# A change to a kernel

A Trainium2 kernel in Tile for eight cores. Each change is traced through the code before it is run; then its result is given, and at the end why.

## The inputs

From the reference program:

~~~python
kernel_name = 'mk_seq_postln_d1_jaxref_r4_2cc779'
~~~

The reference program's inputs, by name, type and shape, before any split over the cores:

~~~text
L0_attn_hidden_states: bfloat16 [4, 1024, 256]
L0_attn_in_proj_w: bfloat16 [1024, 256]
L0_attn_conv_w: bfloat16 [512, 1, 4]
L0_attn_conv_b: bfloat16 [512]
L0_attn_x_proj_w: bfloat16 [48, 512]
L0_attn_dt_proj_w: bfloat16 [512, 16]
L0_attn_dt_proj_b: bfloat16 [512]
L0_attn_A_log: bfloat16 [512, 16]
L0_attn_D: bfloat16 [512]
L0_attn_out_proj_w: bfloat16 [256, 512]
L0_ffn_w1: bfloat16 [256, 1024]
L0_ffn_b1: bfloat16 [1024]
L0_ffn_w2: bfloat16 [1024, 256]
L0_ffn_b2: bfloat16 [256]
~~~

## The kernel

This version passes the check below.

~~~python
import math
from contextlib import ExitStack
import concourse.bass as bass
from concourse import mybir
from concourse.libnrt import (
    PhysicalAddress,
    get_dma_mask_from_physical,
    logical_to_physical_core_id,
)
from concourse.kernels.custom_comms.operand import DstId, remote_transfer
F32 = mybir.dt.float32
BF16 = mybir.dt.bfloat16
F32R = mybir.dt.float32r
ACT = mybir.ActivationFunctionType
ALU = mybir.AluOpType
POOL = mybir.EngineType.Pool
CHUNKS = [(0, 512), (512, 256), (768, 256)]
FRONT = [(0, 512), (512, 512)]
P = 128
N = 16
EPS = 1e-5
def input_shard_spec():
    ax = ("core_a", "core_b")
    return {
        "L0_attn_hidden_states": (ax, None, None),
        "L0_attn_dt_proj_w": ("hbm", None),
        "L0_attn_dt_proj_b": ("hbm",),
        "L0_attn_A_log": ("hbm", None),
        "L0_attn_D": ("hbm",),
    }
def kernel(tc, ins, outs):
    nc = tc.nc
    out = outs[0]
    hs = ins["L0_attn_hidden_states"]
    w_in = ins["L0_attn_in_proj_w"]
    w_xp = ins["L0_attn_x_proj_w"]
    w_conv = ins["L0_attn_conv_w"]
    b_conv = ins["L0_attn_conv_b"]
    w_out = ins["L0_attn_out_proj_w"]
    with ExitStack() as st:
        cp = st.enter_context(tc.sbuf_pool(name="const", bufs=1))
        wk = st.enter_context(tc.sbuf_pool(name="work", bufs=2))
        dp = st.enter_context(tc.tile_pool(name="scratch", bufs=1, space=bass.MemoryType.DRAM))
        ps = st.enter_context(tc.psum_pool(name="ps", bufs=2))
        yr = [cp.tile([P, 2, 2, L // 2], BF16, name=f"yr{c}") for c, (_, L) in enumerate(CHUNKS)]
        fin = [dp.tile([8, P, L // 256, 256], BF16, name=f"fin{c}") for c, (_, L) in enumerate(CHUNKS)]
        st.enter_context(tc.manual_schedule())
        def rows(ap, start, n):
            return ap[bass.ds(start, n), :].rearrange("(t p) m -> p t m", p=P)
        hsn = cp.tile([P, 8, 256], BF16, name="hsn")
        wi = cp.tile([P, 6, 256], BF16, name="wi")
        cw = cp.tile([P, 4, 4], BF16, name="cw")
        cb = cp.tile([P, 4], BF16, name="cb")
        xp = cp.tile([48, 512], BF16, name="xp")
        dtw = cp.tile([P, 2, 16], BF16, name="dtw")
        dtb = cp.tile([P, 2], BF16, name="dtb")
        alog = cp.tile([P, 2, N], BF16, name="alog")
        dd = cp.tile([P, 2], BF16, name="dd")
        wo = cp.tile([P, 2, 512], BF16, name="wo")
        w1 = cp.tile([P, 2, 1024], BF16, name="w1")
        w2 = cp.tile([P, 8, 256], BF16, name="w2")
        b1 = cp.tile([P, 1024], BF16, name="b1")
        b2 = cp.tile([P, 256], BF16, name="b2")
        hres = [cp.tile([P, L // 256, 256], BF16, name=f"hres{c}") for c, (_, L) in enumerate(CHUNKS)]
        def load_hs(j0, nb):
            nc.sync.dma_start(
                out=hsn[:, j0 : j0 + nb, :],
                in_=hs[0, j0 * P : (j0 + nb) * P, :].rearrange("(j p) m -> p j m", p=P),
            )
        cwf = w_conv[:, :, :].rearrange("d o k -> d (o k)")
        cbf = b_conv[:].rearrange("(d o) -> d o", o=1)
        load_hs(0, 4)
        nc.scalar.dma_start(out=wi[:, 0:2, :], in_=rows(w_in, 0, 256))
        nc.sync.dma_start(out=wi[:, 2:4, :], in_=rows(w_in, 256, 256))
        nc.sync.dma_start(out=alog[:], in_=ins["L0_attn_A_log"][:, :].rearrange("(t p) n -> p t n", p=P))
        nc.scalar.dma_start(out=cw[:], in_=cwf.rearrange("(t p) k -> p t k", p=P))
        nc.sync.dma_start(out=xp[:], in_=w_xp[:, :])
        nc.scalar.dma_start(out=cb[:].unsqueeze(2), in_=cbf.rearrange("(t p) k -> p t k", p=P))
        nc.sync.dma_start(out=dtw[:], in_=ins["L0_attn_dt_proj_w"][:, :].rearrange("(t p) r -> p t r", p=P))
        nc.sync.dma_start(out=dtb[:].unsqueeze(2), in_=ins["L0_attn_dt_proj_b"][:].rearrange("(t p o) -> p t o", p=P, o=1))
        load_hs(4, 4)
        nc.sync.dma_start(out=dd[:].unsqueeze(2), in_=ins["L0_attn_D"][:].rearrange("(t p o) -> p t o", p=P, o=1))
        h_sp = nc.sync.partition_id() % 2
        nc.sync.dma_start(out=wi[:, 4:6, :], in_=rows(w_in, 512 + h_sp * 256, 256))
        def load_late():
            nc.sync.dma_start(out=wo[:], in_=w_out[:, :].rearrange("(t p) d -> p t d", p=P))
            for c, (t0, L) in enumerate(CHUNKS):
                nc.sync.dma_start(
                    out=hres[c][:],
                    in_=hs[0, bass.ds(t0 + h_sp * (L // 2), L // 2), :].rearrange("(p j) m -> p j m", p=P),
                )
            nc.sync.dma_start(out=w1[:], in_=ins["L0_ffn_w1"][:, :].rearrange("(t p) w -> p t w", p=P))
            nc.sync.dma_start(out=b1[0:1, :], in_=ins["L0_ffn_b1"][:].rearrange("(o w) -> o w", o=1))
            nc.sync.dma_start(out=w2[:], in_=ins["L0_ffn_w2"][:, :].rearrange("(t p) m -> p t m", p=P))
            nc.sync.dma_start(out=b2[0:1, :], in_=ins["L0_ffn_b2"][:].rearrange("(o w) -> o w", o=1))
        ident = cp.tile([P, P], BF16, name="ident")
        nc.gpsimd.memset(ident[:], 1.0)
        nc.gpsimd.affine_select(
            out=ident[:], in_=ident[:], compare_op=ALU.is_equal, fill=0.0, base=0, pattern=[[-1, P]], channel_multiplier=1
        )
        ones = cp.tile([P, P], BF16, name="ones")
        mhalf = cp.tile([P, 2], F32, name="mhalf")
        nc.gpsimd.memset(mhalf[:], -0.5)
        warm = cp.tile([1, 8], F32, name="warm")
        nc.gpsimd.memset(warm[:], 0.5)
        def table(func):
            w = wk.tile([1, 8], F32, name="warmo", bufs=1)
            nc.scalar.activation(out=w[:], in_=warm[:], func=func)
        def diag(out_ap, vec_ap, k):
            nc.gpsimd.affine_select(
                out=out_ap,
                in_=vec_ap.unsqueeze(2).to_broadcast([P, k, P]),
                compare_op=ALU.is_equal,
                fill=0.0,
                base=0,
                pattern=[[0, k], [-1, P]],
                channel_multiplier=1,
            )
        V, A, G = nc.vector, nc.scalar, nc.gpsimd
        NDA = 8
        da_buf = [cp.tile([P, 1024], F32, name=f"da{i}") for i in range(NDA)]
        for t in da_buf:
            nc.gpsimd.memset(t[:].rearrange("p (g l) -> p g l", l=256)[:, :, 0:1], 0.0)
        xs = cp.tile([P, 4, 1024 + 3], F32R, name="xs")
        nc.gpsimd.memset(xs[:, :, 0:3].bitcast(F32), 0.0)
        xpT = cp.tile([P, 4, 64], F32R, name="xpT")
        nc.gpsimd.memset(xpT[:, :, 16:32].bitcast(F32), 0.0)
        dcw = cp.tile([P, 16, P], F32R, name="dcw")
        diag(dcw[:, 4:8, :], cw[:, 1, :], 4)
        cwf32 = cp.tile([P, 4], F32, name="cwf32")
        nc.gpsimd.tensor_copy(out=cwf32[:], in_=cw[:, 0, :])
        cbf32 = cp.tile([P, 4], F32, name="cbf32")
        nc.gpsimd.tensor_copy(out=cbf32[:], in_=cb[:])
        diag(dcw[:, 8:16, :], cw[:, 2:4, :].rearrange("p t k -> p (t k)"), 8)
        aneg = cp.tile([P, 2, N], F32, name="aneg")
        dtb2 = cp.tile([P, 2], F32, name="dtb2")
        nc.gpsimd.tensor_scalar(out=dtb2[:], in0=dtb[:], scalar1=2.0, scalar2=None, op0=ALU.mult)
        dgd = cp.tile([P, 2, P], F32R, name="dgd")
        diag(dgd[:], dd[:], 2)
        diag(dcw[:, 0:4, :], cw[:, 0, :], 4)
        def mm_tile(shape, dt=F32):
            return ps.tile(shape, dt, name="mm", tag="mm", bufs=2)
        def big_tile(shape, dt=F32):
            return ps.tile(shape, dt, name="b", tag="b", bufs=2)
        def y_tile(d, shape, dt=F32):
            return ps.tile(shape, dt, name=f"y{d}", tag=f"y{d}", bufs=1)
        zero = cp.tile([P, P], BF16, name="zero")
        nc.vector.memset(zero[:], 0.0)
        nc.vector.memset(ones[:], 1.0)
        nc.vector.memset(b1[:], 0.0)
        nc.vector.memset(b2[:], 0.0)
        own_v = nc.vector.partition_id() % 2 * 2
        wsrc = zero[:, 0:P]
        wp = y_tile(0, [P, P])
        for _ in range(24):
            nc.tensor.matmul(wp[:], lhsT=wsrc, rhs=wsrc, start=True, stop=True)
        def fill(n, tile_fn):
            t = tile_fn([P, P])
            for _ in range(n):
                nc.tensor.matmul(t[:], lhsT=wsrc, rhs=wsrc, start=True, stop=True)
        def copy(eng, out, in_):
            if eng is nc.scalar:
                eng.copy(out=out, in_=in_)
            else:
                eng.tensor_copy(out=out, in_=in_)
        nc.scalar.activation(out=aneg[:], in_=alog[:], func=ACT.Exp)
        nc.gpsimd.tensor_scalar(out=aneg[:], in0=aneg[:], scalar1=-1.0, scalar2=None, op0=ALU.mult)
        hsT = cp.tile([P, 2, 1024], BF16, name="hsT")
        wiT = cp.tile([P, 2, 768], BF16, name="wiT")
        u = cp.tile([P, 4, 1024], F32R, name="u")
        sz = cp.tile([P, 2, 1024], BF16, name="sz")
        dtwT = cp.tile([16, 2, P], F32R, name="dtwT")
        delta = cp.tile([P, 2, 1024], F32, name="delta")
        duT = cp.tile([P, 8, 256], BF16, name="duT")
        bT = cp.tile([P, 8, N], BF16, name="bT")
        cdram = dp.tile([N, 1024], BF16, name="cdram")
        cbc = [cp.tile([P, N, L], BF16, name=f"cbc{L}") for L in (512, 256)]
        cbc.append(cbc[0][:].rearrange("p n (h l) -> p (n h) l", h=2)[:, 0:N, :])
        def t_hs(j0, nb, tile_fn, eng):
            if eng is not None:
                pts = [mm_tile([P, nb * P], BF16), big_tile([P, nb * P], BF16)]
                for m in range(2):
                    for j in range(nb):
                        nc.tensor.transpose(pts[m][:, j * P : (j + 1) * P], hsn[:, j0 + j, m * P : (m + 1) * P], ident[:])
                for m in range(2):
                    copy((A, V)[m], hsT[:, m, j0 * P : (j0 + nb) * P], pts[m][:])
                return
            pt = tile_fn([P, 2, nb * P], BF16)
            for m in range(2):
                for j in range(nb):
                    nc.tensor.transpose(pt[:, m, j * P : (j + 1) * P], hsn[:, j0 + j, m * P : (m + 1) * P], ident[:])
            return lambda e: copy(e, hsT[:, :, j0 * P : (j0 + nb) * P], pt[:])
        def t_wi(i0, eng):
            pt = mm_tile([P, 2, 256], BF16)
            for m in range(2):
                for i in range(2):
                    nc.tensor.transpose(pt[:, m, i * P : (i + 1) * P], wi[:, i0 + i, m * P : (m + 1) * P], ident[:])
            if eng is None:
                return lambda e: copy(e, wiT[:, :, i0 * P : (i0 + 2) * P], pt[:])
            copy(eng, wiT[:, :, i0 * P : (i0 + 2) * P], pt[:])
        def x_mm(pt, i, t0, L):
            for m in range(2):
                nc.tensor.matmul(pt, lhsT=wiT[:, m, i * P : (i + 1) * P], rhs=hsT[:, m, t0 : t0 + L], start=(m == 0), stop=(m == 1))
        def xpair(k, t0, L, eng):
            pt = mm_tile([P, 2, L])
            for i in range(2):
                for m in range(2):
                    nc.tensor.matmul(
                        pt[:, i, :], lhsT=wiT[:, m, (2 * k + i) * P : (2 * k + i + 1) * P], rhs=hsT[:, m, t0 : t0 + L],
                        start=(m == 0 and i == 0), stop=(m == 1), skip_group_check=True,
                    )
            copy(eng, xs[:, 2 * k : 2 * k + 2, 3 + t0 : 3 + t0 + L], pt[:])
        def zpair(t0, L):
            pt = mm_tile([P, 2, L])
            for i in range(2):
                for m in range(2):
                    nc.tensor.matmul(
                        pt[:, i, :], lhsT=wiT[:, m, (4 + i) * P : (5 + i) * P], rhs=hsT[:, m, t0 : t0 + L],
                        start=(m == 0 and i == 0), stop=(m == 1), skip_group_check=True,
                    )
            nc.scalar.activation(out=sz[:, :, t0 : t0 + L], in_=pt[:], func=ACT.Silu)
        pending = []
        def x_part(i, t0, L, tile_fn, eng, later=False):
            pt = tile_fn([P, L])
            x_mm(pt[:], i, t0, L)
            pending.append((eng, xs[:, i, 3 + t0 : 3 + t0 + L], pt))
            if not later:
                evac()
        def evac():
            eng, dst, pt = pending.pop(0)
            copy(eng, dst, pt[:])
        def conv_mm(pt, i, t0, L):
            for k in range(4):
                nc.tensor.matmul(pt, lhsT=dcw[:, i * 4 + k, :], rhs=xs[:, i, t0 + k : t0 + k + L], start=(k == 0), stop=(k == 3))
        def conv_act(pt, i, t0, L):
            nc.scalar.activation(out=u[:, i, t0 : t0 + L], in_=pt, func=ACT.Silu, bias=cbf32[:, i : i + 1], scale=1.0)
        def conv(i, t0, L, tile_fn=mm_tile):
            pt = tile_fn([P, L])
            conv_mm(pt[:], i, t0, L)
            conv_act(pt[:], i, t0, L)
        def conv_raw(i, t0, L):
            pt = mm_tile([P, L])
            conv_mm(pt[:], i, t0, L)
            nc.scalar.activation(out=u[:, i, t0 : t0 + L], in_=pt[:], func=ACT.Identity, bias=cbf32[:, i : i + 1])
        def silu_u(t0, L):
            nc.scalar.activation(out=u[:, :, t0 : t0 + L], in_=u[:, :, t0 : t0 + L].bitcast(F32), func=ACT.Silu)
        def z_raw(i, t0, L):
            pt = mm_tile([P, L])
            for m in range(2):
                nc.tensor.matmul(pt[:], lhsT=wiT[:, m, (4 + i) * P : (5 + i) * P], rhs=hsT[:, m, t0 : t0 + L], start=(m == 0), stop=(m == 1))
            nc.scalar.copy(out=sz[:, i, t0 : t0 + L], in_=pt[:])
        def silu_z(t0, L):
            nc.scalar.activation(out=sz[:, :, t0 : t0 + L], in_=sz[:, :, t0 : t0 + L], func=ACT.Silu)
        def z_part(i, t0, L):
            pt = mm_tile([P, L])
            for m in range(2):
                nc.tensor.matmul(pt[:], lhsT=wiT[:, m, (4 + i) * P : (5 + i) * P], rhs=hsT[:, m, t0 : t0 + L], start=(m == 0), stop=(m == 1))
            nc.scalar.activation(out=sz[:, i, t0 : t0 + L], in_=pt[:], func=ACT.Silu)
        xd_t = {}
        xdb_t = {}
        bt_p = {}
        dut_p = {}
        du_t = {}
        def xdbl(c, eng):
            t0, L = FRONT[c]
            pd = mm_tile([64, L])
            for k in range(4):
                nc.tensor.matmul(pd[:], lhsT=xpT[:, k, :], rhs=u[:, k, t0 : t0 + L], start=(k == 0), stop=(k == 3))
            xd = wk.tile([64, 512], BF16, name="xd", bufs=1)
            xdt = wk.tile([16, 512], F32R, name="xdt", bufs=1)
            copy(eng, xdt[:, 0:L], pd[0:16, :])
            xdb_t[c] = (pd, xd)
            xd_t[c] = xdt
        def xd_part(c, eng):
            t0, L = FRONT[c]
            pd, xd = xdb_t[c]
            copy(eng, xd[32:64, 0:L], pd[32:64, :])
            nc.sync.dma_start(out=cdram[:, t0 : t0 + L], in_=xd[48:64, 0:L])
            for k in range(3):
                if t0 <= CHUNKS[k][0] < t0 + L and k < 2:
                    load_cbc(k)
        def load_cbc(k):
            t0, L = CHUNKS[k]
            for q in range(4):
                nc.sync.dma_start(
                    out=cbc[k][:, q * 4 : (q + 1) * 4, :],
                    in_=cdram[q * 4 : (q + 1) * 4, t0 : t0 + L].partition_broadcast(P),
                )
        def bt_part(c, tile_fn=mm_tile):
            t0, L = FRONT[c]
            j0, nb = t0 // P, L // P
            pb = tile_fn([P, nb, N], BF16)
            for j in range(nb):
                nc.tensor.transpose(pb[:, j, :], xdb_t[c][1][32:48, j * P : (j + 1) * P], ident[32:48, 32:48])
            bt_p[c] = pb
        def bt_evac(c, eng):
            t0, L = FRONT[c]
            j0, nb = t0 // P, L // P
            copy(eng, bT[:, j0 : j0 + nb, :], bt_p[c][:])
        def dt_part(c, d):
            t0, L = FRONT[c]
            pv = mm_tile([P, L])
            nc.tensor.matmul(pv[:], lhsT=dtwT[:, d, :], rhs=xd_t[c][:, 0:L], start=True, stop=True)
            nc.scalar.activation(out=delta[:, d, t0 : t0 + L], in_=pv[:], func=ACT.Softplus, bias=dtb2[:, d : d + 1])
        def du_part(c, d):
            t0, L = FRONT[c]
            if d == 0:
                du_t[c] = wk.tile([P, 2, 512], BF16, name="du", bufs=1)
            nc.vector.tensor_tensor(
                out=du_t[c][:, d, 0:L], in0=delta[:, d, t0 : t0 + L], in1=u[:, bass.ds(own_v + d, 1), t0 : t0 + L].bitcast(F32).rearrange("p o l -> p (o l)"), op=ALU.mult
            )
        def dut_part(c, d):
            t0, L = FRONT[c]
            j0, nb = t0 // P, L // P
            pt = mm_tile([P, nb, P], BF16)
            for j in range(nb):
                nc.tensor.transpose(pt[:, j, :], du_t[c][:, d, j * P : (j + 1) * P], ident[:])
            dut_p[c, d] = pt
        def dut_evac(c, d, eng=V):
            t0, L = FRONT[c]
            j0, nb = t0 // P, L // P
            copy(eng, duT[:, j0 : j0 + nb, d * P : (d + 1) * P], dut_p[c, d][:])
        RING = 12
        ring = cp.tile([P, RING, 1024], BF16, name="ring")
        slots = []
        first = []
        for c, (_, L) in enumerate(CHUNKS):
            first.append(len(slots))
            for q in range(N * L // 1024):
                for d in range(2):
                    slots.append((c, q, d))
        NS = len(slots)
        da_t, db_t, b_t, pr_t, carry_t, a0_t, y_t = {}, {}, {}, {}, {}, {}, {}
        def EXP(s):
            if s >= NS:
                return
            c, q, d = slots[s]
            t0, L = CHUNKS[c]
            g = 1024 // L
            da = da_buf[s % NDA]
            da = da[:].rearrange("p (g l) -> p g l", l=L)
            da_t[s] = da
            for j in range(g):
                n = q * g + j
                nc.scalar.activation(out=da[:, j, 1:L], in_=delta[:, d, t0 + 1 : t0 + L], func=ACT.Exp, scale=aneg[:, d, n : n + 1])
        def DB(s):
            if s >= NS:
                return
            c, q, d = slots[s]
            if d:
                return
            t0, L = CHUNKS[c]
            j0, nb, g = t0 // P, L // P, 1024 // L
            db = wk.tile([P, g, nb, P], BF16, name="db", tag="db", bufs=3)
            nc.gpsimd.affine_select(
                out=db[:].rearrange("p g j t -> p (g j) t"),
                in_=bT[:, j0 : j0 + nb, q * g : (q + 1) * g].rearrange("p j g -> p g j").unsqueeze(3).to_broadcast([P, g, nb, P]),
                compare_op=ALU.is_equal, fill=0.0, base=0,
                pattern=[[0, g], [0, nb], [-1, P]], channel_multiplier=1,
            )
            db_t[c, q] = db
        def A0(c):
            t0, _ = CHUNKS[c]
            a0 = wk.tile([P, 2, N], F32, name="a0")
            carry_t[c] = wk.tile([P, 2, N], BF16, name="carry")
            a0_t[c] = a0
            for d in range(2):
                nc.scalar.activation(out=a0[:, d, :], in_=aneg[:, d, :], func=ACT.Exp, scale=delta[:, d, t0 : t0 + 1])
        def CARRY(c, k, eng=G):
            Lp = CHUNKS[c - 1][1]
            g = 1024 // Lp
            w = 8 // g
            r0 = (first[c - 1] + k * w) % RING
            last = ring[:, r0 : r0 + w, :].rearrange("p (q d) (j l) -> p d q j l", d=2, l=Lp)[:, :, :, :, Lp - 1]
            eng.tensor_tensor(
                out=carry_t[c][:, :, k * 4 : (k + 1) * 4].rearrange("p d (q j) -> p d q j", j=g),
                in0=a0_t[c][:, :, k * 4 : (k + 1) * 4].rearrange("p d (q j) -> p d q j", j=g),
                in1=last,
                op=ALU.mult,
            )
        def BMM(s):
            if s >= NS:
                return
            c, q, d = slots[s]
            t0, L = CHUNKS[c]
            j0, nb, g = t0 // P, L // P, 1024 // L
            b = big_tile([P, 1024])
            b_t[s] = b
            for j in range(g):
                for k in range(nb):
                    col = j * L + k * P
                    nc.tensor.matmul(
                        b[:, col : col + P], lhsT=duT[:, j0 + k, d * P : (d + 1) * P], rhs=db_t[c, q][:, j, k, :],
                        start=(col % 512 == 0), stop=(c == 0 and (col + P) % 512 == 0), skip_group_check=True,
                    )
            if c > 0:
                per = 512 // L
                bv = b[:].rearrange("p (j l) -> p j l", l=L)
                n0 = q * g
                for bk in range(2):
                    nc.tensor.matmul(
                        bv[:, bk * per : (bk + 1) * per, 0], lhsT=ident[:], rhs=carry_t[c][:, d, n0 + bk * per : n0 + (bk + 1) * per],
                        start=False, stop=True, skip_group_check=True,
                    )
        def hview(s):
            return ring[:, s % RING, :]
        def SCAN(s):
            da = da_t[s].rearrange("p g l -> p (g l)")
            parts = ((0, 512), (512, 1024)) if s == 0 else ((0, 1024),)
            for i, j in parts:
                nc.vector.tensor_tensor_scan(
                    out=hview(s)[:, i:j], data0=da[:, i:j], data1=b_t[s][:, i:j], initial=0.0, op0=ALU.mult, op1=ALU.add
                )
            if first[1] - NDA <= s < first[1]:
                nc.vector.memset(da_buf[s % NDA][:].rearrange("p (g l) -> p g l", l=512)[:, :, 256:257], 0.0)
        def CM(s, eng):
            c, q, d = slots[s]
            L = CHUNKS[c][1]
            g = 1024 // L
            pr = wk.tile([P, g, L], BF16, name="pr", tag="pr", bufs=3)
            pr_t[s] = pr
            eng.tensor_tensor(
                out=pr[:].rearrange("p g l -> p (g l)"), in0=hview(s), in1=cbc[c][:, q * g : (q + 1) * g, :].rearrange("p g l -> p (g l)"), op=ALU.mult
            )
        def YS(s):
            c, q, d = slots[s]
            t0, L = CHUNKS[c]
            g = 1024 // L
            joint = L == 256
            if q == 0 and (d == 0 or not joint):
                if joint:
                    y = y_tile(0 if c == 1 else 1, [P, 2, L])
                    y_t[c, 0], y_t[c, 1] = y[:, 0, :], y[:, 1, :]
                    y_t[c] = y
                else:
                    y_t[c, d] = y_tile(d, [P, L])[:]
            y = y_t[c, d]
            if "own" not in hold:
                hold["own"] = nc.tensor.partition_id() % 2 * 2
            own_t = hold["own"]
            if q == 0:
                nc.tensor.matmul(
                    y, lhsT=dgd[:, d, :], rhs=u[:, bass.ds(own_t + d, 1), t0 : t0 + L].rearrange("p o l -> p (o l)"), start=(d == 0 or not joint), stop=False, skip_group_check=True
                )
            for k in range(WARM.get(s, 0)):
                nc.tensor.matmul(y[:, 0:P], lhsT=wsrc, rhs=wsrc, start=False, stop=False, skip_group_check=True)
            for j in range(g):
                nc.tensor.matmul(
                    y, lhsT=ident[:], rhs=pr_t[s][:, j, :], start=False, stop=(q == N // g - 1 and j == g - 1), skip_group_check=True
                )
        hold = {}
        def t_hs_start():
            hold["hs"] = t_hs(4, 4, mm_tile, None)
        def t_wi_start():
            hold["wi"] = t_wi(4, None)
        L0 = CHUNKS[0][1]
        t_wi(0, V)
        t_hs(0, 4, mm_tile, V)
        t_wi(2, V)
        table(ACT.Silu)
        def b_tile(shape, dt=F32):
            return big_tile(shape, dt)
        def y0_tile(shape, dt=F32):
            return y_tile(0, shape, dt)
        def y1_tile(shape, dt=F32):
            return y_tile(1, shape, dt)
        wt = y0_tile([P, 448], BF16)
        xpp = wt[:, 0:192].rearrange("p (k c) -> p k c", k=4)
        dtp = wt[0:16, 192:448].rearrange("p (k c) -> p k c", k=2)
        for k in range(4):
            nc.tensor.transpose(xpp[:, k, :], xp[:, k * P : (k + 1) * P], ident[0:48, 0:48])
        for k in range(2):
            nc.tensor.transpose(dtp[:, k, :], dtw[:, k, :], ident[:])
        nc.vector.tensor_copy(out=xpT[:, :, 0:16], in_=xpp[:, :, 0:16])
        nc.vector.tensor_copy(out=xpT[:, :, 32:64], in_=xpp[:, :, 16:48])
        nc.vector.tensor_copy(out=dtwT[:], in_=dtp)
        x0 = mm_tile([P, L0])
        x_mm(x0[:], 0, 0, L0)
        x_part(1, 0, L0, b_tile, V)
        xc0 = delta[:, 0, 0:L0]
        nc.scalar.activation(out=xc0, in_=x0[:], func=ACT.Identity, scale=cwf32[:, 3:4], bias=cbf32[:, 0:1])
        x_part(2, 0, L0, y0_tile, A)
        x_part(3, 0, L0, y1_tile, A)
        for k in (2, 1, 0):
            o = 3 - k
            nc.vector.scalar_tensor_tensor(
                out=xc0[:, o:], in0=x0[:, 0 : L0 - o], scalar=cwf32[:, k : k + 1], in1=xc0[:, o:], op0=ALU.mult, op1=ALU.add
            )
        nc.vector.tensor_copy(out=xs[:, 0, L0 : L0 + 3], in_=x0[:, L0 - 3 : L0])
        conv(1, 0, L0, b_tile)
        nc.scalar.activation(out=u[:, 0, 0:L0], in_=xc0, func=ACT.Silu)
        conv(2, 0, L0, b_tile)
        conv(3, 0, L0, y0_tile)
        table(ACT.Softplus)
        xdbl(0, V)
        xd_part(0, V)
        fill(9, y0_tile)
        dt_part(0, 0)
        dt_part(0, 1)
        table(ACT.Exp)
        bt_part(0, y1_tile)
        fill(20, y0_tile)
        bt_evac(0, V)
        DB(0)
        DB(2)
        du_part(0, 0)
        dut_part(0, 0)
        dut_evac(0, 0)
        EXP(0)
        BMM(0)
        du_part(0, 1)
        dut_part(0, 1)
        dut_evac(0, 1, A)
        t_hs_start()
        BMM(1)
        fill(8, y0_tile)
        EXP(1)
        EXP(2)
        woT = cp.tile([P, 4, 256], BF16, name="woT")
        def t_wo(k):
            pt = mm_tile([P, 2, 256], BF16)
            for kk in range(2):
                for m in range(2):
                    kt = k * 2 + kk
                    nc.tensor.transpose(pt[:, kk, m * P : (m + 1) * P], wo[:, m, kt * P : (kt + 1) * P], ident[:])
            nc.scalar.copy(out=woT[:, 2 * k : 2 * k + 2, :], in_=pt[:])
        eps_t = cp.tile([P, 1], F32, name="eps_t")
        nc.gpsimd.memset(eps_t[:], EPS)
        def ln_stats(src, key, fast):
            J = src.shape[1]
            stats = wk.tile([P, 2, 6], F32, name="stats")
            mv = wk.tile([P, 2, 2], F32, name="mv", bufs=4)
            rstd = wk.tile([P, 2], F32, name="rstd", bufs=4)
            for j in range(J):
                nc.vector.bn_stats(out=stats[:, j, :], in_=src[:, j, :])
            for j in range(J):
                nc.vector.bn_aggr(out=mv[:, j, :], in_=stats[:, j, :])
            if fast:
                nc.scalar.activation(out=rstd[:, 0:J], in_=mv[:, 0:J, 1], func=ACT.Sqrt, bias=eps_t[:])
                nc.vector.reciprocal(out=rstd[:, 0:J], in_=rstd[:, 0:J])
            else:
                nc.vector.tensor_scalar(out=rstd[:, 0:J], in0=mv[:, 0:J, 1], scalar1=EPS, scalar2=None, op0=ALU.add)
                nc.gpsimd.tensor_tensor(out=rstd[:, 0:J], in0=rstd[:, 0:J], in1=mhalf[:, 0:J], op=ALU.pow)
            ln_t[key] = (src, rstd, mv)
        def ln_apply(key, dst, fast):
            src, rstd, mv = ln_t[key]
            J = src.shape[1]
            if fast:
                for j in range(J):
                    nc.vector.tensor_scalar(
                        out=dst[:, j, :], in0=src[:, j, :], scalar1=mv[:, j, 0:1], scalar2=rstd[:, j : j + 1], op0=ALU.subtract, op1=ALU.mult
                    )
                return
            nb = wk.tile([P, 2], F32, name="nb", bufs=4)
            nc.vector.scalar_tensor_tensor(out=nb[:, 0:J], in0=mv[:, 0:J, 0], scalar=-1.0, in1=rstd[:, 0:J], op0=ALU.mult, op1=ALU.mult)
            for j in range(J):
                nc.scalar.activation(out=dst[:, j, :], in_=src[:, j, :], func=ACT.Identity, scale=rstd[:, j : j + 1], bias=nb[:, j : j + 1])
        ln_t = {}
        cc = st.enter_context(
            tc.collective(replica_groups=[list(range(8))], shared_outs=[t[:] for t in yr] + [t[:] for t in fin], sems=2 * len(CHUNKS))
        )
        def arms(engines=(POOL,)):
            for arm in tc.SwitchCoreId(engines, n=512):
                base = arm.logical - arm.logical % 8
                yield arm, arm.logical % 8, lambda r: logical_to_physical_core_id(base + r, arm.node_id_4, trn_type="TRN2")
        def pick(mask, n):
            es = [e for e in range(16) if mask >> e & 1]
            return es[:n]
        yg_t, fo_t, x1_t, x1T_t, hT_t, po_t = {}, {}, {}, {}, {}, {}
        def YG(c):
            t0, L = CHUNKS[c]
            H = L // 2
            yg = wk.tile([P, 2, 2, H], BF16, name="yg", tag=f"yg{c}", bufs=1)
            yg_t[c] = yg
            if c in y_t:
                nc.vector.tensor_tensor(
                    out=yg[:].rearrange("p s d l -> p d s l"), in0=y_t[c][:].rearrange("p d (s l) -> p d s l", s=2),
                    in1=sz[:, :, t0 : t0 + L].rearrange("p d (s l) -> p d s l", s=2), op=ALU.mult,
                )
        def YGD(c, d):
            t0, L = CHUNKS[c]
            nc.vector.tensor_tensor(
                out=yg_t[c][:, :, d, :], in0=y_t[c, d].rearrange("p (s l) -> p s l", s=2),
                in1=sz[:, d, t0 : t0 + L].rearrange("p (s l) -> p s l", s=2), op=ALU.mult,
            )
        def SEND(c):
            for arm, r, phys in arms():
                me = arm.pa.phys
                tr = []
                taken = 0
                for s in range(2):
                    dst = phys((r & ~1) + s)
                    es = pick(get_dma_mask_from_physical(me, dst) & ~taken, 8)
                    mask = sum(1 << e for e in es)
                    taken |= mask
                    pa = PhysicalAddress.from_phys(dst)
                    tr.append(
                        remote_transfer(
                            dst_ids=[DstId(rid=pa.rid, pnc=pa.pnc)], dma_engine_mask=mask, remote_sem=cc.sems[c].sem,
                            src=yg_t[c][:, s, :, :], dst=yr[c][:, r & 1, :, :],
                        )
                    )
                cc.remote_dma_fused(tr)
            cc.wait_inc(cc.sems[c], 16, acquire=[yr[c][:]])
        def NT(c):
            return CHUNKS[c][1] // 256
        def T1(c, tile_fn=mm_tile):
            nt = NT(c)
            fo_t[c] = wk.tile([P, nt, 256], BF16, name="fo", tag=f"fo{c}", bufs=1)
            po = tile_fn([P, nt, 256])
            for j in range(nt):
                nc.tensor.matmul(po[:, j, :], lhsT=ident[:], rhs=hres[c][:, j, :], start=(j == 0), stop=False, skip_group_check=True)
                for k in range(4):
                    lhs = yr[c][:, k // 2, k % 2, :].rearrange("p (t j) -> p j t", j=nt)[:, j, :]
                    nc.tensor.matmul(
                        po[:, j, :], lhsT=lhs, rhs=woT[:, k, :], start=False, stop=(k == 3 and j == nt - 1), skip_group_check=True
                    )
            po_t[c, 0] = po
        def ST(c, k, fast=False):
            ln_stats(po_t[c, k][:], (c, k), fast)
        def AP1(c, fast=False):
            x1 = wk.tile([P, 2, 256], BF16, name="x1")
            x1_t[c] = x1
            ln_apply((c, 0), x1[:], fast)
        def T2(c, tile_fn=mm_tile):
            nt = NT(c)
            pt = tile_fn([P, nt, 2, P], BF16)
            for j in range(nt):
                for m in range(2):
                    nc.tensor.transpose(pt[:, j, m, :], x1_t[c][:, j, m * P : (m + 1) * P], ident[:])
            x1T = wk.tile([P, 2, 2, P], BF16, name="x1T", bufs=1)
            x1T_t[c] = x1T
            nc.scalar.copy(out=x1T[:, 0:nt], in_=pt[:])
        def AP2(c, fast=False):
            ln_apply((c, 1), fo_t[c][:], fast)
        ph_t = {}
        def T3b(c, j, q, tile_fn=mm_tile):
            ph = tile_fn([P, 4, P])
            ph_t[c, j, q] = ph
            for w in range(4):
                wt = q * 4 + w
                nc.tensor.matmul(
                    ph[:, w, :], lhsT=b1[:, wt * P : (wt + 1) * P], rhs=ones[:], start=(w == 0), stop=False, skip_group_check=True
                )
        def T3m(c, j, q, eng):
            if q == 0:
                hT_t[c, j] = wk.tile([P, 8, P], BF16, name="hT")
            hT = hT_t[c, j]
            ph = ph_t[c, j, q]
            for w in range(4):
                wt = q * 4 + w
                for m in range(2):
                    nc.tensor.matmul(
                        ph[:, w, :], lhsT=w1[:, m, wt * P : (wt + 1) * P], rhs=x1T_t[c][:, j, m, :],
                        start=False, stop=(w == 3 and m == 1), skip_group_check=True,
                    )
            if eng is nc.scalar:
                nc.scalar.activation(out=hT[:, 4 * q : 4 * q + 4, :], in_=ph[:], func=ACT.Relu)
            else:
                nc.vector.tensor_scalar(out=hT[:, 4 * q : 4 * q + 4, :], in0=ph[:], scalar1=0.0, scalar2=None, op0=ALU.max)
        def T3(c, j, q, eng):
            T3b(c, j, q)
            T3m(c, j, q, eng)
        def T4(c, j, tile_fn=mm_tile):
            if j == 0:
                po_t[c, 1] = tile_fn([P, NT(c), 256])
            pf = po_t[c, 1][:, j, :]
            last = NT(c) - 1
            nc.tensor.matmul(pf, lhsT=ones[:], rhs=b2[:], start=(j == 0), stop=False, skip_group_check=True)
            nc.tensor.matmul(pf, lhsT=ident[:], rhs=x1_t[c][:, j, :], start=False, stop=False, skip_group_check=True)
            for w in range(8):
                nc.tensor.matmul(pf, lhsT=hT_t[c, j][:, w, :], rhs=w2[:, w, :], start=False, stop=(w == 7 and j == last), skip_group_check=True)
        def T5(c):
            t0, L = CHUNKS[c]
            H = L // 2
            fo = fo_t[c]
            fs = cc.sems[len(CHUNKS) + c]
            for arm, r, phys in arms((POOL, mybir.EngineType.SP)):
                me = arm.pa.phys
                es = pick(get_dma_mask_from_physical(me, phys(0)), 8)
                pa = PhysicalAddress.from_phys(phys(0))
                cc.remote_dma_fused(
                    [
                        remote_transfer(
                            dst_ids=[DstId(rid=pa.rid, pnc=pa.pnc)], dma_engine_mask=sum(1 << e for e in es),
                            remote_sem=fs.sem, src=fo[:].rearrange("p j m -> p (j m)"), dst=fin[c][r, :, :, :].rearrange("p j m -> p (j m)"),
                        )
                    ]
                )
                if r == 0:
                    cc.wait_inc(fs, 64, acquire=[fin[c][:]])
                    nc.sync.dma_start(
                        out=out[:, t0 : t0 + L, :].rearrange("b (x t) m -> b x (t m)", x=16),
                        in_=fin[c][:].rearrange("(b h) p j m -> b (h p j m)", h=2).rearrange("b (x f) -> b x f", x=16),
                    )
        f1, f2 = first[1], first[2]
        F1 = FRONT[1]
        DVE_CM = {4, 11, 14, 19, 24, 29, 31}
        WARM = {s: 7 for s in range(NS)}
        for s in range(8):
            WARM[s] = 0
        for s in range(24, 29):
            WARM[s] = 2
        pre = {
            13: [lambda: CARRY(1, 1)],
            15: [lambda: CARRY(1, 2)],
            17: [lambda: CARRY(1, 3)],
            19: [lambda: CARRY(2, 0)],
            21: [lambda: CARRY(2, 1)],
            23: [lambda: CARRY(2, 2)],
            26: [lambda: CARRY(2, 3)],
        }
        post = {
            0: [lambda: hold["hs"](V), lambda: EXP(3)],
            1: [lambda: x_part(0, *F1, mm_tile, A), lambda: x_part(1, *F1, mm_tile, V), lambda: EXP(4), load_late],
            2: [lambda: x_part(2, *F1, mm_tile, A), lambda: x_part(3, *F1, mm_tile, V), lambda: EXP(5), lambda: EXP(6)],
            3: [t_wi_start, lambda: EXP(7), lambda: conv_raw(0, *F1)],
            4: [lambda: hold["wi"](V), lambda: EXP(8), lambda: conv_raw(1, *F1)],
            5: [lambda: EXP(9), lambda: conv_raw(2, *F1)],
            6: [lambda: EXP(10), lambda: conv_raw(3, *F1)],
            7: [lambda: EXP(11), lambda: table(ACT.Silu), lambda: z_part(0, *FRONT[0]), lambda: z_part(1, *FRONT[0])],
            8: [lambda: z_part(0, *F1), lambda: silu_u(*F1), lambda: z_part(1, *F1), lambda: table(ACT.Softplus)],
            9: [lambda: xdbl(1, A)],
            10: [lambda: xd_part(1, V), lambda: dt_part(1, 0), lambda: dt_part(1, 1), lambda: bt_part(1), lambda: A0(1), lambda: EXP(12)],
            11: [lambda: bt_evac(1, V), lambda: CARRY(1, 0, V), lambda: EXP(13), lambda: A0(2), lambda: du_part(1, 0), lambda: EXP(14)],
            12: [lambda: dut_part(1, 0), lambda: du_part(1, 1), lambda: EXP(15), lambda: EXP(16)],
            13: [lambda: dut_evac(1, 0), lambda: dut_part(1, 1), lambda: EXP(17), lambda: EXP(18)],
            14: [lambda: dut_evac(1, 1), lambda: EXP(19)],
            15: [lambda: t_wo(0)],
            16: [lambda: t_wo(1)],
            17: [lambda: YG(0), lambda: YGD(0, 0), lambda: load_cbc(2)],
            18: [lambda: YGD(0, 1), lambda: SEND(0)],
            19: [lambda: T1(0)],
            20: [lambda: ST(0, 0)],
            21: [lambda: AP1(0)],
            22: [lambda: T2(0)],
            23: [lambda: T3(0, 0, 0, A)],
            24: [lambda: T3(0, 0, 1, A)],
            25: [lambda: T3(0, 1, 0, A)],
            26: [lambda: T3(0, 1, 1, A), lambda: YG(1), lambda: SEND(1)],
            27: [lambda: T4(0, 0, y0_tile), lambda: T1(1)],
            28: [lambda: T4(0, 1), lambda: ST(1, 0), lambda: table(ACT.Sqrt)],
            29: [lambda: AP1(1), lambda: ST(0, 1)],
            30: [lambda: T2(1), lambda: T3(1, 0, 0, A), lambda: AP2(0), lambda: T5(0)],
            31: [lambda: YS(NS - 2), lambda: T3(1, 0, 1, A), lambda: T4(1, 0, y0_tile)],
        }
        for s in range(NS):
            for fn in pre.get(s, ()):
                fn()
            DB(s + 4)
            if s:
                BMM(s + 1)
            SCAN(s)
            if s == 11:
                CM(11, V)
            elif s - 1 in DVE_CM and s != 12:
                CM(s - 1, V)
            if s not in DVE_CM:
                CM(s, G)
            if s >= 15:
                EXP(s + 5)
            if s == NS - 1:
                YS(s - 2)
            for fn in post.get(s, ()):
                fn()
            if 2 <= s < NS - 1:
                YS(s - 2)
        CM(NS - 1, V)
        YS(NS - 1)
        YG(2)
        SEND(2)
        ST(1, 1, True)
        AP2(1, True)
        fill(16, b_tile)
        T1(2)
        T3b(2, 0, 0)
        T3b(2, 0, 1, b_tile)
        ST(2, 0, True)
        AP1(2, True)
        T5(1)
        T2(2, b_tile)
        T3m(2, 0, 0, A)
        T3m(2, 0, 1, V)
        T4(2, 0)
        ST(2, 1, True)
        AP2(2, True)
        T5(2)
~~~

## The check

Each version is built for the chip and then run in the instruction-level simulator with its race detector on. The run must end, and the outputs must be finite and agree with the reference within bounds. A version can fail by a data race, a semaphore race, a deadlock, NaN or inf, wrong values, a read of memory that it has not written, or a refusal by the build. The simulator fills memory that was never written with NaN and refuses most reads of bytes that still belong to an earlier tile. Tile gives a tile its slot at its first write; tiles of one tag take their slots in the order in which the code first writes them, while other ready work may be reordered; a deadlock over slots is found when the kernel is built. The race detector takes semaphore waits and drains, with what follows from them, as order. Queue order serves between TensorE's matmuls and transposes, except in the row-tile case below; on another engine it does not order a compute instruction's write after an earlier compute instruction's read, whatever the distance. It also counts as data races, when nothing orders them, two engines on one PSUM bank and 32-partition quadrant, reads included; two matmuls from different row tiles of one tiling mode into one bank and quadrant; and two Pool instructions in which different Q7 cores both read or both write the same 16 partitions, the cores being counted from each operand's start partition. A wait on an engine's compute instruction covers its earlier compute instructions. Most reads of SBUF or PSUM bytes last written under another tensor's name are refused, padding included.

## Change 1, to the kernel above

~~~diff
--- before.py
+++ after.py
@@ -556,6 +556,37 @@
             for j in range(J):
                 nc.scalar.activation(out=dst[:, j, :], in_=src[:, j, :], func=ACT.Identity, scale=rstd[:, j : j + 1], bias=nb[:, j : j + 1])
         ln_t = {}
+        lna = {}
+        junk = cp.tile([P, 256], BF16, name="junk")
+        def P1(c, k):
+            src = po_t[c, k][:]
+            J = src.shape[1]
+            sm = wk.tile([P, 4, 2], F32, name="sm", bufs=4)
+            lna[c, k] = (src, sm)
+            for j in range(J):
+                nc.scalar.activation(out=junk[:], in_=src[:, j, :], func=ACT.Identity, accum_out=sm[:, 0, j : j + 1])
+            nc.gpsimd.tensor_scalar(out=sm[:, 1, 0:J], in0=sm[:, 0, 0:J], scalar1=-1.0 / 256, scalar2=None, op0=ALU.mult)
+        def P2(c, k):
+            src, sm = lna[c, k]
+            J = src.shape[1]
+            for j in range(J):
+                nc.scalar.activation(out=junk[:], in_=src[:, j, :], func=ACT.Square, bias=sm[:, 1, j : j + 1], accum_out=sm[:, 2, j : j + 1])
+        def P2b(c, k):
+            src, sm = lna[c, k]
+            J = src.shape[1]
+            nc.gpsimd.tensor_scalar(out=sm[:, 2, 0:J], in0=sm[:, 2, 0:J], scalar1=1.0 / 256, scalar2=EPS, op0=ALU.mult, op1=ALU.add)
+            nc.gpsimd.tensor_tensor(out=sm[:, 2, 0:J], in0=sm[:, 2, 0:J], in1=mhalf[:, 0:J], op=ALU.pow)
+            nc.gpsimd.tensor_tensor(out=sm[:, 3, 0:J], in0=sm[:, 2, 0:J], in1=sm[:, 1, 0:J], op=ALU.mult)
+        def P3(c, k):
+            src, sm = lna[c, k]
+            J = src.shape[1]
+            if k == 0:
+                x1_t[c] = wk.tile([P, 2, 256], BF16, name="x1")
+                dst = x1_t[c]
+            else:
+                dst = fo_t[c]
+            for j in range(J):
+                nc.scalar.activation(out=dst[:, j, :], in_=src[:, j, :], func=ACT.Identity, scale=sm[:, 2, j : j + 1], bias=sm[:, 3, j : j + 1])
         cc = st.enter_context(
             tc.collective(replica_groups=[list(range(8))], shared_outs=[t[:] for t in yr] + [t[:] for t in fin], sems=2 * len(CHUNKS))
         )
@@ -695,33 +726,38 @@
                     )
         f1, f2 = first[1], first[2]
         F1 = FRONT[1]
-        DVE_CM = {4, 11, 14, 19, 24, 29, 31}
+        DVE_CM = {4, 9, 14, 19, 24, 29, 31}
         WARM = {s: 7 for s in range(NS)}
         for s in range(8):
             WARM[s] = 0
-        for s in range(24, 29):
+        for s in range(21, 27):
             WARM[s] = 2
         pre = {
             13: [lambda: CARRY(1, 1)],
             15: [lambda: CARRY(1, 2)],
             17: [lambda: CARRY(1, 3)],
             19: [lambda: CARRY(2, 0)],
-            21: [lambda: CARRY(2, 1)],
+            20: [lambda: P1(0, 0)],
+            21: [lambda: CARRY(2, 1), lambda: P2b(0, 0)],
             23: [lambda: CARRY(2, 2)],
             26: [lambda: CARRY(2, 3)],
+            27: [lambda: P1(0, 1)],
+            28: [lambda: P2b(0, 1)],
+            29: [lambda: P1(1, 0)],
+            30: [lambda: P2b(1, 0)],
         }
         post = {
             0: [lambda: hold["hs"](V), lambda: EXP(3)],
-            1: [lambda: x_part(0, *F1, mm_tile, A), lambda: x_part(1, *F1, mm_tile, V), lambda: EXP(4), load_late],
-            2: [lambda: x_part(2, *F1, mm_tile, A), lambda: x_part(3, *F1, mm_tile, V), lambda: EXP(5), lambda: EXP(6)],
+            1: [lambda: x_part(0, *F1, mm_tile, A), lambda: x_part(1, *F1, mm_tile, A), lambda: EXP(4), load_late],
+            2: [lambda: x_part(2, *F1, mm_tile, A), lambda: x_part(3, *F1, mm_tile, A), lambda: EXP(5), lambda: EXP(6)],
             3: [t_wi_start, lambda: EXP(7), lambda: conv_raw(0, *F1)],
             4: [lambda: hold["wi"](V), lambda: EXP(8), lambda: conv_raw(1, *F1)],
             5: [lambda: EXP(9), lambda: conv_raw(2, *F1)],
             6: [lambda: EXP(10), lambda: conv_raw(3, *F1)],
             7: [lambda: EXP(11), lambda: table(ACT.Silu), lambda: z_part(0, *FRONT[0]), lambda: z_part(1, *FRONT[0])],
             8: [lambda: z_part(0, *F1), lambda: silu_u(*F1), lambda: z_part(1, *F1), lambda: table(ACT.Softplus)],
-            9: [lambda: xdbl(1, A)],
-            10: [lambda: xd_part(1, V), lambda: dt_part(1, 0), lambda: dt_part(1, 1), lambda: bt_part(1), lambda: A0(1), lambda: EXP(12)],
+            9: [lambda: xdbl(1, A), lambda: xd_part(1, A)],
+            10: [lambda: dt_part(1, 0), lambda: dt_part(1, 1), lambda: bt_part(1), lambda: A0(1), lambda: EXP(12)],
             11: [lambda: bt_evac(1, V), lambda: CARRY(1, 0, V), lambda: EXP(13), lambda: A0(2), lambda: du_part(1, 0), lambda: EXP(14)],
             12: [lambda: dut_part(1, 0), lambda: du_part(1, 1), lambda: EXP(15), lambda: EXP(16)],
             13: [lambda: dut_evac(1, 0), lambda: dut_part(1, 1), lambda: EXP(17), lambda: EXP(18)],
@@ -731,18 +767,18 @@
             17: [lambda: YG(0), lambda: YGD(0, 0), lambda: load_cbc(2)],
             18: [lambda: YGD(0, 1), lambda: SEND(0)],
             19: [lambda: T1(0)],
-            20: [lambda: ST(0, 0)],
-            21: [lambda: AP1(0)],
+            20: [lambda: P2(0, 0)],
+            21: [lambda: P3(0, 0)],
             22: [lambda: T2(0)],
-            23: [lambda: T3(0, 0, 0, A)],
-            24: [lambda: T3(0, 0, 1, A)],
-            25: [lambda: T3(0, 1, 0, A)],
-            26: [lambda: T3(0, 1, 1, A), lambda: YG(1), lambda: SEND(1)],
-            27: [lambda: T4(0, 0, y0_tile), lambda: T1(1)],
-            28: [lambda: T4(0, 1), lambda: ST(1, 0), lambda: table(ACT.Sqrt)],
-            29: [lambda: AP1(1), lambda: ST(0, 1)],
-            30: [lambda: T2(1), lambda: T3(1, 0, 0, A), lambda: AP2(0), lambda: T5(0)],
-            31: [lambda: YS(NS - 2), lambda: T3(1, 0, 1, A), lambda: T4(1, 0, y0_tile)],
+            23: [lambda: T3(0, 0, 0, A), lambda: T3(0, 0, 1, A)],
+            24: [lambda: T3(0, 1, 0, A)],
+            25: [lambda: T3(0, 1, 1, A), lambda: T4(0, 0)],
+            26: [lambda: T4(0, 1), lambda: YG(1), lambda: SEND(1)],
+            27: [lambda: P2(0, 1)],
+            28: [lambda: T1(1), lambda: P3(0, 1), lambda: T5(0)],
+            29: [lambda: P2(1, 0)],
+            30: [lambda: P3(1, 0), lambda: table(ACT.Sqrt)],
+            31: [lambda: T2(1), lambda: YS(NS - 2)],
         }
         for s in range(NS):
             for fn in pre.get(s, ()):
@@ -751,9 +787,7 @@
             if s:
                 BMM(s + 1)
             SCAN(s)
-            if s == 11:
-                CM(11, V)
-            elif s - 1 in DVE_CM and s != 12:
+            if s - 1 in DVE_CM:
                 CM(s - 1, V)
             if s not in DVE_CM:
                 CM(s, G)
@@ -769,19 +803,21 @@
         YS(NS - 1)
         YG(2)
         SEND(2)
+        T3(1, 0, 0, A)
+        T3(1, 0, 1, A)
+        T4(1, 0, y0_tile)
         ST(1, 1, True)
         AP2(1, True)
-        fill(16, b_tile)
-        T1(2)
-        T3b(2, 0, 0)
-        T3b(2, 0, 1, b_tile)
+        T1(2, b_tile)
         ST(2, 0, True)
         AP1(2, True)
         T5(1)
+        T3b(2, 0, 0)
+        T3b(2, 0, 1)
         T2(2, b_tile)
         T3m(2, 0, 0, A)
         T3m(2, 0, 1, V)
-        T4(2, 0)
+        T4(2, 0, b_tile)
         ST(2, 1, True)
         AP2(2, True)
         T5(2)
~~~

### Trace

1. The diff, hunk by hunk.
 - New P1, P2, P2b, P3: a layer norm on ScalarE and Pool. New SBUF: `junk` (512 bytes) and `sm`, `[P, 4, 2]` F32, bufs=4. It reads `po_t` in PSUM and writes `x1` or `fo`.
 - `DVE_CM`: 11 becomes 9. WARM=2 moves to s = 21..26.
 - `pre` gains P1 and P2b at 20, 21, 27..30.
 - `post` 1 and 2: two xs evacuations move from VectorE to ScalarE. `xd_part(1)` moves to trip 9, on ScalarE.
 - `post` 20..31: T3, T4, T1, T5 and the norm pieces move; `T4(0, 0)` goes from tag y0 to mm.
 - The s == 11 special case of CM is gone.
 - Tail: T3(1) and T4(1) come first, fill is removed, T1(2) and T4(2) use tag b, and both T3b(2) use mm.

2. Norm algebra. With 256 columns, P1 makes sm[0] = sum and sm[1] = -sum/256. P2 makes `Square` with `bias=sm[:, 1, j : j + 1]`, so sm[2] is the sum of (x - mean)². P2b gives (sm[2]/256 + EPS)^-0.5, then sm[3] = rstd·(-mean). P3 computes rstd·x - mean·rstd, which is the old result. For c=1, J=1, and only column 0 of each row of sm is written and read. Values hold.

3. Legality. P1, P2 and P3 read PSUM on ScalarE, which may read it. Pool touches only `sm` and `mhalf`, both SBUF. The Trainium skill's ScalarE page gives the instruction per-partition scale and bias pointers and an accumulator output; sm is F32. The Pool `pow` with `mhalf` is the existing form. All Pool operands start at partition 0, so each core stays on its own 16 partitions.

4. Are the new intermediates ordered? `sm` is a Tile tile: ScalarE's accumulator write, Pool's read and ScalarE's later bias read are emitted as P1 (pre 20), P2 (post 20), P2b (pre 21), P3 (post 21). Tile derives the waits from these accesses. `junk` is written only by ScalarE and never read. The producer always precedes its consumer in the code.

5. Tag mm, two slots: could an allocation wait on a reader emitted later? The allocations from trip 19 on are:
 - T1(0) po00 takes slot X; readers P1, P2, P3 are done by post 21.
 - T2(0) takes Y, read by the x1T copy.
 - T3(0,0,0) X, after P3(0,0); T3(0,0,1) Y; T3(0,1,0) X; T3(0,1,1) Y, each after the preceding ReLU.
 - `T4(0, 0)` at 25 takes X as po01; readers P1 at 27, P2 at 27, P3 at 28.
 - T1(1) at 28 takes Y, po10, after the ReLU of T3(0,1,1).
 - T2(1) at 31 takes X; po01's last reader, P3(0,1), is at 28.
 - T3(1,0,0) Y, po10's last reader being P3(1,0) at 30; T3(1,0,1) X.
 - T3b(2,0,0) Y and T3b(2,0,1) X, after both ReLUs.
 Every reader stands before the allocation that needs the slot, so no slot cycle arises here.

6. Tags b and y. After BMM(31), `T1(2, b_tile)` takes BMM(30)'s slot, read by SCAN(30). `T2(2, b_tile)` takes BMM(31)'s, read by SCAN(31). `T4(2, 0, b_tile)` takes po20's, whose last reader AP1(2) is emitted earlier. `T4(1, 0, y0_tile)` follows YG(1) at 26, the last reader of chunk 1's y0 tile. The first matmul of each has start true and covers its columns. No stall.

7. Work tags. x1 has 2 slots: c=0 at 21, c=1 at 30, c=2 in the tail; the third needs T4(0,1), at 26. hT has 2: hT(1,0) needs T4(0,0), at 25; hT(2,0) needs T4(0,1). x1T has one: T2(1) at 31 follows T3(0,1,1) at 25, and T2(2) follows T3(1,0,1). fo0 is allocated in T1(0), written by P3(0,1), then read by T5(0) in the same trip.

8. Does each CM still run once before its YS? Trips: s=5 runs CM(4,V); s=9 runs none for itself; s=10 runs CM(9,V), then CM(10,G); s=11 runs CM(11,G); s=12 has 11 outside the set, so only CM(12,G). s=30 runs CM(29,V); s=31 leaves CM(31,V) to the tail. YS(9) is at the end of 11, after CM(9). For pr with 3 slots, CM(9) replaces pr(6), read by YS(6) at trip 8; CM(10) replaces pr(7), read at trip 9; CM(11) replaces pr(8), read at trip 10. Each closes.

9. `xd_part(1, A)` at 9. xdbl(1) writes pd in mm, ScalarE copies rows 0..15 to xdt and rows 32..63 to xd, and the DMA reads `xd[48:64]`. bt_part(0), the former reader of xd, was in the prologue. load_cbc(1) fills cbc[1], a separate tile, before CM(16). In trip 10, dt_part and bt_part allocate mm after both pd copies. The x_part changes swap only the evacuating engine.

10. WARM adds zero·zero with start false on a y region already started at q == 0. Finite zeros leave the sum unchanged.

11. Collectives. SEND(1) at 26 precedes T1(1) at 28. T5(0) at 28 lies after SEND(1) and before SEND(2) on every core, as the old order had it. Core 0's `cc.wait_inc(fs, 64` needs 8 senders × 8 engines; the others reach T5(0) needing only SEND(0) and SEND(1), which core 0 has already issued. No cross-core cycle.

12. SBUF bytes, at 32-byte rounding. The const pool is about 180,352: da 32,768, ring 24,576, cbc 24,576, xs 16,448, u 16,384, dcw and delta 8,192 each, and the rest 49,216. The work pool was about 31,648. Before: 212,000. Added: 512 + 4·32 = 640, giving 212,640, and the unused `nb` tag drops 128: 212,512. The skill's SBUF page puts usable space at about 208 KiB, 212,992 bytes. It fits with a few hundred bytes left, assuming no unseen allocation.

13. Table functions. `Square` and `Identity` between Exps at most cause a table load, since the build places a load before any activation that needs one. That costs time only.

14. Weighing. No certain fault is met. The riskiest new access is P3(0,1) reading po01 in mm at 28 with T1(1) allocated just before; it closes because T1(1) takes the other slot and T2(1), which takes po01's, is at 31. The residual risk is the narrow SBUF margin. The forecast is a pass.

Verdict before the run: it passes the check (chance of passing: 83 in 100).

### Result

The version passed the check.

## Why change 1 passed

A near version deadlocked:

~~~text
concourse.bass_interp.DeadlockException: Deadlock detected!
Tile junk_2452 (needed by I-2453, InstActivation from kernel.py::567) is waiting for a slot of tag 'junk' (without tag= or offset=, a tile's tag is its name) of pool 'work' (bufs=1); all of that tag's slots are held by junk_2447.
If the tiles on a line above must be live at the same time, raise bufs= for their tag or give some of them another tag.
Core 0, ins I-2454, InstTensorScalarPtr from kernel.py::568 deadlocked waiting for instruction I-2453, InstActivation from kernel.py::567 to complete in instruction I-2454
[cut]
~~~

From that version to this one (the hunks that bear on the fault; 2 others are left out):

~~~diff
--- before.py
+++ after.py
@@ -558,23 +558,26 @@
         ln_t = {}
         lna = {}
+        junk = cp.tile([P, 256], BF16, name="junk")
         def P1(c, k):
             src = po_t[c, k][:]
             J = src.shape[1]
             sm = wk.tile([P, 4, 2], F32, name="sm", bufs=4)
-            junk = wk.tile([P, 256], BF16, name="junk", bufs=1)
-            lna[c, k] = (src, sm, junk)
+            lna[c, k] = (src, sm)
             for j in range(J):
                 nc.scalar.activation(out=junk[:], in_=src[:, j, :], func=ACT.Identity, accum_out=sm[:, 0, j : j + 1])
             nc.gpsimd.tensor_scalar(out=sm[:, 1, 0:J], in0=sm[:, 0, 0:J], scalar1=-1.0 / 256, scalar2=None, op0=ALU.mult)
         def P2(c, k):
-            src, sm, junk = lna[c, k]
+            src, sm = lna[c, k]
             J = src.shape[1]
             for j in range(J):
                 nc.scalar.activation(out=junk[:], in_=src[:, j, :], func=ACT.Square, bias=sm[:, 1, j : j + 1], accum_out=sm[:, 2, j : j + 1])
+        def P2b(c, k):
+            src, sm = lna[c, k]
+            J = src.shape[1]
             nc.gpsimd.tensor_scalar(out=sm[:, 2, 0:J], in0=sm[:, 2, 0:J], scalar1=1.0 / 256, scalar2=EPS, op0=ALU.mult, op1=ALU.add)
             nc.gpsimd.tensor_tensor(out=sm[:, 2, 0:J], in0=sm[:, 2, 0:J], in1=mhalf[:, 0:J], op=ALU.pow)
             nc.gpsimd.tensor_tensor(out=sm[:, 3, 0:J], in0=sm[:, 2, 0:J], in1=sm[:, 1, 0:J], op=ALU.mult)
         def P3(c, k):
-            src, sm, _ = lna[c, k]
+            src, sm = lna[c, k]
             J = src.shape[1]
             if k == 0:
@@ -735,7 +738,12 @@
             17: [lambda: CARRY(1, 3)],
             19: [lambda: CARRY(2, 0)],
-            21: [lambda: CARRY(2, 1)],
+            20: [lambda: P1(0, 0)],
+            21: [lambda: CARRY(2, 1), lambda: P2b(0, 0)],
             23: [lambda: CARRY(2, 2)],
             26: [lambda: CARRY(2, 3)],
+            27: [lambda: P1(0, 1)],
+            28: [lambda: P2b(0, 1)],
+            29: [lambda: P1(1, 0)],
+            30: [lambda: P2b(1, 0)],
         }
         post = {
@@ -760,16 +768,16 @@
             18: [lambda: YGD(0, 1), lambda: SEND(0)],
             19: [lambda: T1(0)],
-            20: [lambda: P1(0, 0)],
-            21: [lambda: P2(0, 0)],
-            22: [lambda: P3(0, 0)],
-            23: [lambda: T2(0)],
-            24: [lambda: T3(0, 0, 0, A)],
-            25: [lambda: T3(0, 0, 1, A)],
-            26: [lambda: T3(0, 1, 0, A), lambda: YG(1), lambda: SEND(1)],
-            27: [lambda: T3(0, 1, 1, A)],
-            28: [lambda: T4(0, 0, y0_tile), lambda: T4(0, 1), lambda: T1(1)],
-            29: [lambda: P1(0, 1), lambda: P1(1, 0)],
-            30: [lambda: P2(1, 0), lambda: P2(0, 1)],
-            31: [lambda: P3(1, 0), lambda: P3(0, 1), lambda: table(ACT.Sqrt), lambda: YS(NS - 2)],
+            20: [lambda: P2(0, 0)],
+            21: [lambda: P3(0, 0)],
+            22: [lambda: T2(0)],
+            23: [lambda: T3(0, 0, 0, A), lambda: T3(0, 0, 1, A)],
+            24: [lambda: T3(0, 1, 0, A)],
+            25: [lambda: T3(0, 1, 1, A), lambda: T4(0, 0)],
+            26: [lambda: T4(0, 1), lambda: YG(1), lambda: SEND(1)],
+            27: [lambda: P2(0, 1)],
+            28: [lambda: T1(1), lambda: P3(0, 1), lambda: T5(0)],
+            29: [lambda: P2(1, 0)],
+            30: [lambda: P3(1, 0), lambda: table(ACT.Sqrt)],
+            31: [lambda: T2(1), lambda: YS(NS - 2)],
         }
         for s in range(NS):
~~~

The place most easily broken is the scratch output `junk` of the new ScalarE norm. Here `junk = cp.tile([P, 256], BF16, name="junk")` is made once, in the const pool, so only the first P1, which writes it first, asks for a slot for it. Each write to it comes from ScalarE, and nothing reads it.

The near version had `junk = wk.tile([P, 256], BF16, name="junk", bufs=1)` inside P1 and kept the tile in `lna` for P2. Trip 29 ran P1(0, 1) and P1(1, 0) back to back, and P2(0, 1) came only at 30. The second tile needed the single slot, held until P2(0, 1), which ScalarE reaches after the blocked P1. The message says exactly this: junk_2452, for I-2453, waits for the slot held by junk_2447. The numbering likely fits J=2 and then J=1. I-2454, the Pool scaling, waits on I-2453.

The deciding rule is from the code and the message: a tag with bufs=1 cannot hold two tiles that are both still to be used. The new order, P1(0, 1) and P2(0, 1) in trip 27 and P1(1, 0) at 29, also removes the overlap. `sm` is safe: three P1 calls against bufs=4. The PSUM tags hold because each slot's last reader is emitted before the next allocation.

On a chip. No chip run of this version is shown, and a pass in the simulator leaves that open.

The trace in hindsight. The forecast was right. Step 5 decided most of it: recounted, each mm allocation follows the last reader of its slot, with po01 read by P3(0, 1) at 28 and its slot taken by T2(1) at 31. Steps 6 to 8 and the byte totals of step 12 also recount correctly: 212,512 bytes, a few hundred below the limit of about 208 KiB.

Step 9 is false in "bt_part(0), the former reader of xd": xd_part(0) also has a DMA reading `xd[48:64, 0:L]`, so there were two readers; Tile orders both.

The slot lifetime of `junk` was not tested: step 4 notes only that ScalarE alone writes it and that it is never read. Step 12 rested on assumed rounding and no unseen allocation; the pass settles that the space suffices.

To carry over. When a change adds a scratch tile to a helper that is called several times and keeps it for a later stage, check how many are live at once against bufs=, or whether it is allocated once outside the helper.
